# A change to a kernel

A Trainium2 kernel in Tile for eight cores. Each change is traced through the code before it is run; then its result is given, and at the end why.

## The inputs

From the reference program:

~~~python
kernel_name = 'mk_xattn_ffn_d1_seqx_r2_265ded'
~~~

The reference program's inputs, by name, type and shape, before any split over the cores:

~~~text
x: bfloat16 [2, 2048, 512]
ctx_768: bfloat16 [2, 77, 384]
L0_xattn_norm_g: bfloat16 [512]
L0_xattn_norm_b: bfloat16 [512]
L0_xattn_tnorm_g: bfloat16 [384]
L0_xattn_tnorm_b: bfloat16 [384]
L0_xattn_Wq: bfloat16 [512, 512]
L0_xattn_bq: bfloat16 [512]
L0_xattn_Wk: bfloat16 [384, 512]
L0_xattn_bk: bfloat16 [512]
L0_xattn_Wv: bfloat16 [384, 512]
L0_xattn_bv: bfloat16 [512]
L0_ffn_U1: bfloat16 [512, 128]
L0_ffn_V1: bfloat16 [128, 2048]
L0_ffn_b1: bfloat16 [2048]
L0_ffn_U2: bfloat16 [2048, 128]
L0_ffn_V2: bfloat16 [128, 512]
L0_ffn_b2: bfloat16 [512]
~~~

## The kernel

This version passes the check below.

~~~python
import ml_dtypes
import numpy as np
import concourse.bass as bass
from concourse import mybir
from concourse.libnrt import PhysicalAddress, get_dma_mask_from_physical, logical_to_physical_core_id
BF = mybir.dt.bfloat16
F32 = mybir.dt.float32
AX = mybir.AxisListType
ALU = mybir.AluOpType
AF = mybir.ActivationFunctionType
ENG = mybir.EngineType
H, HD, N, D, L = 16, 32, 77, 512, 384
EPS = 1e-5
PAIRS = 2
TOK = 256
def input_shard_spec():
    return {"x": ("core_a", ("core_b", "hbm"), None), "ctx_768": ("core_a", None, None)}
def _route(arm):
    rank = arm.logical % 8
    root = logical_to_physical_core_id((arm.logical - rank) % 128, arm.node_id_4 & 1, trn_type="TRN2")
    return rank, PhysicalAddress.from_phys(root), get_dma_mask_from_physical(arm.pa.phys % 128, root)
def _arrivals(arm):
    me = arm.pa.phys % 128
    n = 0
    for r in range(1, 8):
        src = logical_to_physical_core_id((arm.logical + r) % 128, arm.node_id_4 & 1, trn_type="TRN2")
        n += bin(get_dma_mask_from_physical(src, me)).count("1")
    return n
def _consts():
    sel = np.zeros((4, HD, 4, N), np.float32)
    for g in range(4):
        sel[:, g, g, :] = -1.0
    return np.eye(128, dtype=np.float32).astype(ml_dtypes.bfloat16), sel.reshape(128, 4 * N).astype(ml_dtypes.bfloat16)
def kernel(tc, ins, outs):
    nc = tc.nc
    out = outs[0]
    x = ins["x"]
    ctx = ins["ctx_768"]
    w = {k.replace("L0_xattn_", "").replace("L0_ffn_", "f_"): v for k, v in ins.items()}
    of = out.rearrange("b (c i p) d -> p (b c) i d", p=128, i=4)
    ident_c, sel_c = _consts()
    cst_d = nc.inline_tensor(ident_c, name="kconsts")
    sel_d = nc.inline_tensor(sel_c, name="kconsts2")
    with (
        tc.sbuf_pool(name="const", bufs=1) as cp,
        tc.sbuf_pool(name="work", bufs=2) as wp,
        tc.sbuf_pool(name="small", bufs=6) as sp,
        tc.psum_pool(name="psS", bufs=2) as ps_s,
        tc.psum_pool(name="psB", bufs=4) as ps_b,
        tc.psum_pool(name="psY", bufs=2) as ps_y,
    ):
        x_sb = [cp.tile([128, D], BF, name=f"x{i}") for i in range(4)]
        vec1 = cp.tile([22, 128], BF, name="vec1")
        vec2 = cp.tile([16, 128], BF, name="vec2")
        where = {"norm_g": (vec1, 0), "norm_b": (vec1, 4), "tnorm_g": (vec1, 8), "tnorm_b": (vec1, 11), "bq": (vec1, 14), "bk": (vec1, 18), "f_b1": (vec2, 0)}
        def load_vec(eng, nm):
            v, r = where[nm]
            n = w[nm].shape[0] // 128
            eng.dma_start(out=v[r:r + n, :], in_=w[nm].rearrange("(a b) -> a b", b=128))
        ctx_sb = cp.tile([N, L], BF, name="ctx")
        cst = cp.tile([128, 128], BF, name="cst")
        ident = cst[:]
        wk = cp.tile([128, 3, D], BF, name="wk")
        wq = cp.tile([128, 4, D], BF, name="wq")
        wv = cp.tile([128, 3, D], BF, name="wv")
        sel = cp.tile([128, 4, N], BF, name="sel")
        bv = cp.tile([1, D], BF, name="bv")
        u1 = cp.tile([128, 4, 128], BF, name="u1")
        v1 = cp.tile([128, 2048], BF, name="v1")
        u2 = cp.tile([128, 16, 128], BF, name="u2")
        v2 = cp.tile([128, D], BF, name="v2")
        b2 = cp.tile([128, D], BF, name="b2")
        zero = cp.tile([128, D], BF, name="zero")
        mhalf = cp.tile([128, 3], F32, name="mhalf")
        ones = cp.tile([1, 128], BF, name="ones")
        kT = cp.tile([128, 4, N], BF, name="kT")
        mx = [cp.tile([128, 128], BF, name=f"mx{i}") for i in range(4)]
        xnT = [cp.tile([128, 4, TOK], BF, name=f"xnT{j}") for j in range(PAIRS)]
        xh = [cp.tile([128, D], BF, name=f"xh{i}") for i in range(4)]
        qTs = [cp.tile([128, 4, TOK], BF, name=f"qT{j}") for j in range(PAIRS)]
        ch = cp.tile([N, L], BF, name="ch")
        va = cp.tile([N, H, HD + 1], BF, name="va")
        cT = cp.tile([128, 3, N], BF, name="cT")
        vcol1 = cp.tile([128, 22], F32, name="vcol1")
        vcol2 = cp.tile([128, 16], F32, name="vcol2")
        x1 = [cp.tile([128, D], BF, name=f"x1_{i}") for i in range(4)]
        xb = [cp.tile([128, D], F32, name=f"xb{i}") for i in range(4)]
        mT = [cp.tile([128, TOK], BF, name=f"mT{j}") for j in range(PAIRS)]
        eT = [cp.tile([N, H, TOK], BF, name=f"eT{j}") for j in range(PAIRS)]
        b1z = cp.tile([128, 2048], BF, name="b1z")
        onesq = cp.tile([128, 128], BF, name="onesq")
        u1c = cp.tile([128, 4, 128], BF, name="u1c")
        mean = cp.tile([128, 128], BF, name="mean")
        x1T = [cp.tile([128, 4, 128], BF, name=f"x1T{i}") for i in range(4)]
        pr = [cp.tile([128, 128], BF, name=f"pr{i}") for i in range(4)]
        pT = [cp.tile([128, 128], BF, name=f"pT{i}") for i in range(4)]
        gT = [cp.tile([128, 16, 128], BF, name=f"g{i}") for i in range(4)]
        qF = [cp.tile([128, 128], BF, name=f"qF{i}") for i in range(4)]
        obuf = [cp.tile([128, D], BF, name=f"o{i}") for i in range(4)]
        recv = [cp.tile([128, 8, D], BF, name=f"recv{i}") for i in range(4)]
        def col(nm, k):
            v, r = where[nm]
            return (vcol1 if v is vec1 else vcol2)[:, r + k:r + k + 1]
        def loads():
            sy, ac, po = nc.sync, nc.scalar, nc.gpsimd
            def xl(eng, i):
                eng.dma_start(out=x_sb[i][:], in_=x[0, i * 128:(i + 1) * 128, :])
            xl(sy, 0)
            ac.dma_start(out=ctx_sb[:], in_=ctx[0])
            xl(sy, 1)
            ac.dma_start(out=cst[:], in_=cst_d[:, :])
            load_vec(sy, "norm_g")
            load_vec(sy, "norm_b")
            load_vec(ac, "tnorm_g")
            load_vec(ac, "tnorm_b")
            load_vec(po, "bq")
            load_vec(po, "bk")
            po.dma_start(out=wk[:], in_=w["Wk"].rearrange("(k p) d -> p k d", p=128))
            sy.dma_start(out=wq[:], in_=w["Wq"].rearrange("(k p) d -> p k d", p=128))
            xl(sy, 2)
            xl(sy, 3)
            load_vec(sy, "f_b1")
            sy.dma_start(out=wv[:], in_=w["Wv"].rearrange("(k p) d -> p k d", p=128))
            sy.dma_start(out=bv[:], in_=w["bv"].rearrange("(o d) -> o d", o=1))
            sy.dma_start(out=sel[:].rearrange("p a n -> p (a n)"), in_=sel_d[:, :])
            sy.dma_start(out=u1[:], in_=w["f_U1"].rearrange("(k p) r -> p k r", p=128))
            sy.dma_start(out=v1[:], in_=w["f_V1"][:, :])
            sy.dma_start(out=b2[:], in_=w["f_b2"][:].partition_broadcast(128))
            sy.dma_start(out=u2[:], in_=w["f_U2"].rearrange("(k p) r -> p k r", p=128))
            sy.dma_start(out=v2[:], in_=w["f_V2"][:, :])
        def setup():
            nc.vector.memset(zero[:], 0.0)
            nc.vector.memset(mhalf[:], -0.5)
            nc.vector.memset(ones[:], 1.0)
            nc.vector.memset(mean[:], -1.0 / D)
            nc.vector.memset(va[:], 1.0)
            for i in range(4):
                nc.vector.memset(mx[i][:], 0.0)
        def gelu_table():
            nc.scalar.activation(dummy[:], mhalf[:, 0:1], AF.Gelu_apprx_tanh)
        dummy = cp.tile([128, 1], F32, name="dummy")
        def setup2():
            nc.scalar.activation(dummy[:], mhalf[:, 0:1], AF.Exp)
            busy(10)
        def busy(n):
            wu = ps_s.tile([128, D], F32, tag="s", name="wu")
            for r in range(n):
                nc.tensor.matmul(wu[:], lhsT=zero[:, 0:128], rhs=zero[:], start=True, stop=True)
        def ln_stats(srcs, p, ab):
            n = len(srcs)
            st = sp.tile([128, 3, 6], F32, tag="st", name="st")
            mv = sp.tile([128, 3, 2], F32, tag="mv", name="mv")
            ve = sp.tile([128, 3], F32, tag="ve", name="ve")
            rs = sp.tile([128, 3], F32, tag="rs", name="rs")
            for i, src in enumerate(srcs):
                nc.vector.bn_stats(out=st[:p[i], i, :], in_=src)
            for i in range(n):
                nc.vector.bn_aggr(out=mv[:p[i], i, :], in_=st[:p[i], i, :])
            nc.vector.tensor_scalar(ve[:p[0], 0:n], mv[:p[0], 0:n, 1], ab[0], ab[1], op0=ALU.mult, op1=ALU.add)
            nc.gpsimd.tensor_tensor(rs[:p[0], 0:n], ve[:p[0], 0:n], mhalf[:p[0], 0:n], op=ALU.pow)
            return [(mv[:p[i], i, 0:1], rs[:p[i], i:i + 1]) for i in range(n)]
        def ln_apply(dst, src, mr, eng=None):
            mu, rs = mr
            (eng or nc.vector).tensor_scalar(dst, src, mu, rs, op0=ALU.subtract, op1=ALU.mult)
        XAB = (1.0 + EPS, EPS * EPS)
        def vectors1():
            vps = ps_s.tile([128, 1024], BF, tag="s")
            nc.tensor.transpose(vps[:, 0:22], vec1[:], ident[0:22, 0:22])
            nc.vector.tensor_copy(vcol1[:], vps[:, 0:22])
        def vectors2():
            vps = ps_s.tile([128, 1024], BF, tag="s")
            nc.tensor.transpose(vps[:, 0:16], vec2[:], ident[0:16, 0:16])
            nc.scalar.copy(vcol2[:], vps[:, 0:16])
        def xT(j, act):
            for kk in range(2):
                ps = ps_y.tile([128, 4, TOK], BF, tag="y", name="xps")
                for t in range(2):
                    for k in range(2):
                        nc.tensor.transpose(ps[:, k, t * 128:(t + 1) * 128], xh[2 * j + t][:, (2 * kk + k) * 128:(2 * kk + k + 1) * 128], ident)
                for k in range(2 * kk, 2 * kk + 2):
                    if kk in act:
                        nc.scalar.activation(xnT[j][:, k, :], ps[:, k % 2, :], AF.Identity, bias=col("norm_b", k), scale=col("norm_g", k))
                    else:
                        nc.vector.tensor_scalar(xnT[j][:, k, :], ps[:, k % 2, :], col("norm_g", k), col("norm_b", k), op0=ALU.mult, op1=ALU.add)
        def q_proj(j, g, eng):
            if j == 0:
                ps = ps_b.tile([128, TOK], F32, tag="b", name="qps")
            else:
                ps = ps_y.tile([128, TOK], F32, tag="y", name="qps")
            for k in range(4):
                nc.tensor.matmul(ps[:], lhsT=wq[:, k, g * 128:(g + 1) * 128], rhs=xnT[j][:, k, :], start=(k == 0), stop=(k == 3))
            if eng is nc.scalar:
                nc.scalar.activation(qTs[j][:, g, :], ps[:], AF.Identity, bias=col("bq", g), scale=1.0)
            else:
                nc.vector.tensor_scalar(qTs[j][:, g, :], ps[:], col("bq", g), None, op0=ALU.add)
        def ctx_T():
            cps = ps_y.tile([128, 8, 128], BF, tag="y")
            for k in range(3):
                nc.tensor.transpose(cps[:, k, 0:N], ch[:, k * 128:(k + 1) * 128], ident[0:N, 0:N])
            for k in range(3):
                nc.vector.tensor_scalar(cT[:, k, :], cps[:, k, 0:N], col("tnorm_g", k), col("tnorm_b", k), op0=ALU.mult, op1=ALU.add)
        def k_proj():
            kps = ps_y.tile([128, 4, 128], F32, tag="y", name="kps")
            for g in range(4):
                for k in range(3):
                    nc.tensor.matmul(kps[:, g, 0:N], lhsT=wk[:, k, g * 128:(g + 1) * 128], rhs=cT[:, k, :], start=(k == 0), stop=(k == 2))
            nc.vector.tensor_tensor(kT[:], kps[:, :, 0:N], vcol1[:, 18:22].unsqueeze(2).broadcast_to([128, 4, N]), op=ALU.add)
        def v_proj():
            vp = ps_y.tile([128, D], F32, tag="y", name="vp")
            for k in range(3):
                nc.tensor.matmul(vp[0:N], lhsT=cT[:, k, :], rhs=wv[:, k, :], start=(k == 0), stop=False)
            nc.tensor.matmul(vp[0:N], lhsT=ones[:, 0:N], rhs=bv[:], start=False, stop=True)
            nc.vector.tensor_copy(va[:, :, 0:HD], vp[0:N].rearrange("p (h d) -> p h d", d=HD))
        def s_max(j, t, rg, warm=True):
            r = slice(HD * rg, HD * rg + HD)
            ps = ps_s.tile([128, 4, N], F32, tag="s", name="sps")
            if warm:
                nc.tensor.matmul(ps[:].rearrange("p g n -> p (g n)"), lhsT=zero[:, 0:128], rhs=zero[:, 0:4 * N], start=True, stop=True)
            for g in range(4):
                nc.tensor.matmul(ps[:, g, :], lhsT=qTs[j][r, g, t * 128:(t + 1) * 128], rhs=kT[r, g, :], start=True, stop=True)
            nc.vector.reduce_max(out=mx[2 * j + t][:, HD * rg:HD * rg + 4], in_=ps[:], axis=AX.X)
        def max_T(j):
            mp = ps_s.tile([128, 1024], BF, tag="s", name="mp")
            for t in range(2):
                nc.tensor.transpose(mp[:, t * 128:(t + 1) * 128], mx[2 * j + t][:], ident)
            nc.vector.tensor_copy(mT[j][:], mp[:, 0:TOK])
        def scores_exp(j, hf, rp):
            rgs = (2 * rp, 2 * rp + 1)
            ps = [ps_b.tile([128, 2, TOK], F32, tag="b", name="stps") for _ in rgs]
            for gi in range(2):
                g = 2 * hf + gi
                for q, rg in enumerate(rgs):
                    r = slice(HD * rg, HD * rg + HD)
                    nc.tensor.matmul(ps[q][0:N, gi, :], lhsT=kT[r, g, :], rhs=qTs[j][r, g, :], start=True, stop=False)
                for q, rg in enumerate(rgs):
                    r = slice(HD * rg, HD * rg + HD)
                    nc.tensor.matmul(ps[q][0:N, gi, :], lhsT=sel[r, g, :], rhs=mT[j][r, :], start=False, stop=True)
            ev = eT[j][:].rearrange("p (g r) t -> p g r t", r=4)
            for q, rg in enumerate(rgs):
                nc.scalar.activation(ev[:, 2 * hf:2 * hf + 2, rg, :], ps[q][0:N], AF.Exp, scale=float(1.0 / np.sqrt(HD)))
        yps = {}
        def pv(i):
            j, t = i // 2, i % 2
            pool, tg = (ps_s, "s") if i == 3 else (ps_y, "y")
            yps[i] = [pool.tile([128, 8, HD + 1], F32, tag=tg, name=f"yp{hf}") for hf in range(2)]
            for h in range(H):
                nc.tensor.matmul(yps[i][h // 8][:, h % 8, :], lhsT=eT[j][:, h, t * 128:(t + 1) * 128], rhs=va[:, h, :], start=True, stop=True)
        def recip(i):
            ri = sp.tile([128, H], F32, tag="ri", name="ri")
            for hf in range(2):
                nc.vector.reciprocal(out=ri[:, 8 * hf:8 * hf + 8].unsqueeze(2), in_=yps[i][hf][:, :, HD:HD + 1])
            return ri, wp.tile([128, H, HD], BF, tag="ys", name="ys")
        def scale(i, hf, ry):
            ri, ys = ry
            nc.vector.tensor_tensor(ys[:, 8 * hf:8 * hf + 8, :], yps[i][hf][:, :, 0:HD], ri[:, 8 * hf:8 * hf + 8].unsqueeze(2).broadcast_to([128, 8, HD]), op=ALU.mult)
        def resid(i, ry):
            nc.vector.tensor_tensor(x1[i][:], ry[1][:].rearrange("p h d -> p (h d)"), x_sb[i][:], op=ALU.add)
        def residual_bias(i):
            nc.gpsimd.tensor_tensor(xb[i][:], x1[i][:], b2[:], op=ALU.add)
        class Stats:
            def __init__(self, src):
                self.src = src
                self.st = sp.tile([128, 6], F32, tag="st1", name="st1")
                self.mv = sp.tile([128, 2], F32, tag="mv1", name="mv1")
                self.ve = sp.tile([128, 1], F32, tag="ve1", name="ve1")
                self.rs = sp.tile([128, 1], F32, tag="rs1", name="rs1")
            def bn(self):
                nc.vector.bn_stats(out=self.st[:], in_=self.src)
            def aggr(self):
                nc.vector.bn_aggr(out=self.mv[:], in_=self.st[:])
            def rstd(self):
                nc.vector.tensor_scalar(self.ve[:], self.mv[:, 1:2], 1.0, EPS, op0=ALU.mult, op1=ALU.add)
                nc.gpsimd.tensor_tensor(self.rs[:], self.ve[:], mhalf[:, 0:1], op=ALU.pow)
        hps = {}
        def center_u1():
            ps = ps_s.tile([128, 128], F32, tag="s", name="cps1")
            for k in range(4):
                nc.tensor.matmul(ps[:], lhsT=mean[:], rhs=u1[:, k, :], start=(k == 0), stop=(k == 3))
            nc.vector.tensor_tensor(u1c[:], u1[:], ps[:].unsqueeze(1).broadcast_to([128, 4, 128]), op=ALU.add)
        def x1_T(i, eng):
            pool, tg = (ps_s, "s") if i < 2 else (ps_b, "b")
            ps = pool.tile([128, 8, 128], BF, tag=tg, name="hps")
            for k in range(4):
                nc.tensor.transpose(ps[:, k, :], x1[i][:, k * 128:(k + 1) * 128], ident)
            if eng is nc.scalar:
                nc.scalar.copy(x1T[i][:], ps[:, 0:4, :])
            else:
                nc.vector.tensor_copy(x1T[i][:], ps[:, 0:4, :])
        def p_mm(i, st):
            pool, tg = (ps_s, "s") if i < 2 else (ps_b, "b")
            ps = pool.tile([128, 128], F32, tag=tg, name="pps")
            for k in range(4):
                nc.tensor.matmul(ps[:], lhsT=x1T[i][:, k, :], rhs=u1c[:, k, :], start=(k == 0), stop=(k == 3))
            nc.vector.tensor_scalar(pr[i][:], ps[:], st.rs[:], None, op0=ALU.mult)
        qps = {}
        def p_T(i):
            pool, tg = (ps_s, "s") if i < 2 else (ps_b, "b")
            ps = pool.tile([128, 1024], BF, tag=tg, name="pTp")
            nc.tensor.transpose(ps[:, 0:128], pr[i][:], ident)
            nc.vector.tensor_copy(pT[i][:], ps[:, 0:128])
        def v1_gelu(i, q, fold):
            hp = ps_b.tile([128, 4, 128], F32, tag="b", name="hp")
            for f in range(4 * q, 4 * q + 4):
                nc.tensor.matmul(hp[:, f % 4, :], lhsT=v1[:, f * 128:(f + 1) * 128], rhs=pT[i][:], start=True, stop=not fold)
                if fold:
                    nc.tensor.matmul(hp[:, f % 4, :], lhsT=b1z[:, f * 128:(f + 1) * 128], rhs=onesq[:], start=False, stop=True)
            if fold:
                nc.scalar.activation(gT[i][:, 4 * q:4 * q + 4, :], hp[:], AF.Gelu_apprx_tanh)
            else:
                for f in range(4 * q, 4 * q + 4):
                    nc.scalar.activation(gT[i][:, f, :], hp[:, f % 4, :], AF.Gelu_apprx_tanh, bias=col("f_b1", f), scale=1.0)
        def u2_mm(i, q):
            if q == 0:
                qps[i] = ps_y.tile([128, 128], F32, tag="y", name="qp")
            for f in range(4 * q, 4 * q + 4):
                nc.tensor.matmul(qps[i][:], lhsT=u2[:, f, :], rhs=gT[i][:, f, :], start=(f == 0), stop=(f == 15))
        def q_copy(i):
            nc.vector.tensor_copy(qF[i][:], qps[i][:])
        def v2_out(i):
            op = ps_s.tile([128, D], F32, tag="s", name="op")
            nc.tensor.matmul(op[:], lhsT=qF[i][:], rhs=v2[:], start=True, stop=True)
            nc.vector.tensor_tensor(obuf[i][:], op[:], xb[i][:], op=ALU.add)
        with tc.collective(replica_groups=[list(range(8))], shared_outs=[r[:] for r in recv], sems=4) as cc:
            def send(i):
                for arm in tc.SwitchCoreId([ENG.Pool, ENG.SP], n=256):
                    rank, pa, mask = _route(arm)
                    if rank != 0:
                        cc.remote_dma(recv[i][:, rank, :], obuf[i][:], remote_sem=cc.sems[i], pid=pa.pnc, routing_id=pa.rid, dma_engine_mask=mask)
                    else:
                        if i == 0:
                            cc.wait_entry_barrier(synchronizes=[r[:] for r in recv])
                        cc.wait_inc(cc.sems[i], _arrivals(arm), acquire=[recv[i][:]])
                        nc.sync.dma_start(out=of[:, 0, i], in_=obuf[i][:])
                        nc.sync.dma_start(out=of[:, 1:8, i], in_=recv[i][:, 1:8])
            with tc.manual_schedule(engines={ENG.PE, ENG.Activation, ENG.DVE, ENG.Pool, ENG.SP}):
                setup()
                loads()
                setup2()
                n = ln_stats([x_sb[0][:], x_sb[1][:]], (128, 128), XAB)
                nk = ln_stats([ctx_sb[:]], (N,), (1.0, EPS))
                ln_apply(xh[0][:], x_sb[0][:], n[0])
                ln_apply(xh[1][:], x_sb[1][:], n[1])
                vectors1()
                ln_apply(ch[:], ctx_sb[:], nk[0])
                busy(2)
                xT(0, (0,))
                ctx_T()
                busy(3)
                q_proj(0, 0, nc.scalar)
                q_proj(0, 1, nc.scalar)
                n = ln_stats([x_sb[2][:], x_sb[3][:]], (128, 128), XAB)
                nc.gpsimd.memset(onesq[:], 1.0)
                nc.gpsimd.memset(b1z[:], 0.0)
                nc.gpsimd.dma_start(out=b1z[0:1, :], in_=w["f_b1"].rearrange("(o d) -> o d", o=1))
                k_proj()
                q_proj(0, 2, nc.scalar)
                q_proj(0, 3, nc.scalar)
                ln_apply(xh[2][:], x_sb[2][:], n[0])
                ln_apply(xh[3][:], x_sb[3][:], n[1])
                s_max(0, 0, 0)
                s_max(0, 0, 1)
                xT(1, (0, 1))
                s_max(0, 0, 2)
                s_max(0, 0, 3)
                for rg in range(4):
                    s_max(0, 1, rg)
                q_proj(1, 0, nc.scalar)
                q_proj(1, 1, nc.scalar)
                max_T(0)
                q_proj(1, 2, nc.scalar)
                q_proj(1, 3, nc.vector)
                scores_exp(0, 0, 0)
                scores_exp(0, 0, 1)
                s_max(1, 0, 0)
                s_max(1, 0, 1)
                v_proj()
                scores_exp(0, 1, 0)
                s_max(1, 0, 2)
                s_max(1, 0, 3)
                scores_exp(0, 1, 1)
                center_u1()
                for rg in range(4):
                    s_max(1, 1, rg)
                pv(0)
                max_T(1)
                ra = recip(0)
                scale(0, 0, ra)
                scale(0, 1, ra)
                scores_exp(1, 0, 0)
                pv(1)
                scores_exp(1, 0, 1)
                rb = recip(1)
                resid(0, ra)
                sa = Stats(x1[0][:])
                scale(1, 0, rb)
                sa.bn()
                scale(1, 1, rb)
                sa.aggr()
                resid(1, rb)
                sa.rstd()
                x1_T(0, nc.vector)
                scores_exp(1, 1, 0)
                sb = Stats(x1[1][:])
                sb.bn()
                sb.aggr()
                sb.rstd()
                scores_exp(1, 1, 1)
                gelu_table()
                p_mm(0, sa)
                x1_T(1, nc.vector)
                p_T(0)
                p_mm(1, sb)
                vectors2()
                pv(2)
                F = (True, True, False, False)
                v1_gelu(0, 0, F[0])
                p_T(1)
                pv(3)
                v1_gelu(0, 1, F[1])
                residual_bias(0)
                rc = recip(2)
                scale(2, 0, rc)
                scale(2, 1, rc)
                resid(2, rc)
                sc = Stats(x1[2][:])
                sc.bn()
                rd = recip(3)
                sc.aggr()
                scale(3, 0, rd)
                sc.rstd()
                scale(3, 1, rd)
                residual_bias(1)
                seq = [(i, q) for i in range(4) for q in range(4)]
                for n, (i, q) in enumerate(seq):
                    u2_mm(i, q)
                    if q == 3:
                        q_copy(i)
                    if n + 2 < 16:
                        v1_gelu(*seq[n + 2], F[seq[n + 2][1]])
                    if q == 0 and i > 0:
                        v2_out(i - 1)
                        send(i - 1)
                    if n == 0:
                        x1_T(2, nc.vector)
                        resid(3, rd)
                        sd = Stats(x1[3][:])
                        sd.bn()
                        sd.aggr()
                        sd.rstd()
                        residual_bias(2)
                        residual_bias(3)
                    if n == 2:
                        p_mm(2, sc)
                    if n == 3:
                        x1_T(3, nc.vector)
                    if n == 4:
                        p_T(2)
                    if n == 6:
                        p_mm(3, sd)
                    if n == 8:
                        p_T(3)
                v2_out(3)
                send(3)
~~~

## The check

Each version is built for the chip and then run in the instruction-level simulator with its race detector on. The run must end, and the outputs must be finite and agree with the reference within bounds. A version can fail by a data race, a semaphore race, a deadlock, NaN or inf, wrong values, a read of memory that it has not written, or a refusal by the build. The simulator fills memory that was never written with NaN and refuses most reads of bytes that still belong to an earlier tile. Tile gives a tile its slot at its first write; tiles of one tag take their slots in the order in which the code first writes them, while other ready work may be reordered; a deadlock over slots is found when the kernel is built.

## Change 1, to the kernel above

~~~diff
--- before.py
+++ after.py
@@ -50,9 +50,9 @@
         tc.psum_pool(name="psY", bufs=2) as ps_y,
     ):
         x_sb = [cp.tile([128, D], BF, name=f"x{i}") for i in range(4)]
-        vec1 = cp.tile([22, 128], BF, name="vec1")
-        vec2 = cp.tile([16, 128], BF, name="vec2")
-        where = {"norm_g": (vec1, 0), "norm_b": (vec1, 4), "tnorm_g": (vec1, 8), "tnorm_b": (vec1, 11), "bq": (vec1, 14), "bk": (vec1, 18), "f_b1": (vec2, 0)}
+        vec1 = cp.tile([18, 128], BF, name="vec1")
+        vec2 = cp.tile([20, 128], BF, name="vec2")
+        where = {"norm_g": (vec1, 0), "norm_b": (vec1, 4), "tnorm_g": (vec1, 8), "tnorm_b": (vec1, 11), "bq": (vec1, 14), "bk": (vec2, 16), "f_b1": (vec2, 0)}
         def load_vec(eng, nm):
             v, r = where[nm]
             n = w[nm].shape[0] // 128
@@ -72,6 +72,7 @@
         b2 = cp.tile([128, D], BF, name="b2")
         zero = cp.tile([128, D], BF, name="zero")
         mhalf = cp.tile([128, 3], F32, name="mhalf")
+        mone = cp.tile([128, 1], F32, name="mone")
         ones = cp.tile([1, 128], BF, name="ones")
         kT = cp.tile([128, 4, N], BF, name="kT")
         mx = [cp.tile([128, 128], BF, name=f"mx{i}") for i in range(4)]
@@ -81,8 +82,8 @@
         ch = cp.tile([N, L], BF, name="ch")
         va = cp.tile([N, H, HD + 1], BF, name="va")
         cT = cp.tile([128, 3, N], BF, name="cT")
-        vcol1 = cp.tile([128, 22], F32, name="vcol1")
-        vcol2 = cp.tile([128, 16], F32, name="vcol2")
+        vcol1 = cp.tile([128, 18], F32, name="vcol1")
+        vcol2 = cp.tile([128, 20], F32, name="vcol2")
         x1 = [cp.tile([128, D], BF, name=f"x1_{i}") for i in range(4)]
         xb = [cp.tile([128, D], F32, name=f"xb{i}") for i in range(4)]
         mT = [cp.tile([128, TOK], BF, name=f"mT{j}") for j in range(PAIRS)]
@@ -114,12 +115,12 @@
             load_vec(ac, "tnorm_g")
             load_vec(ac, "tnorm_b")
             load_vec(po, "bq")
-            load_vec(po, "bk")
             po.dma_start(out=wk[:], in_=w["Wk"].rearrange("(k p) d -> p k d", p=128))
             sy.dma_start(out=wq[:], in_=w["Wq"].rearrange("(k p) d -> p k d", p=128))
+            load_vec(sy, "bk")
+            load_vec(sy, "f_b1")
             xl(sy, 2)
             xl(sy, 3)
-            load_vec(sy, "f_b1")
             sy.dma_start(out=wv[:], in_=w["Wv"].rearrange("(k p) d -> p k d", p=128))
             sy.dma_start(out=bv[:], in_=w["bv"].rearrange("(o d) -> o d", o=1))
             sy.dma_start(out=sel[:].rearrange("p a n -> p (a n)"), in_=sel_d[:, :])
@@ -132,6 +133,7 @@
             nc.vector.memset(zero[:], 0.0)
             nc.vector.memset(mhalf[:], -0.5)
             nc.vector.memset(ones[:], 1.0)
+            nc.vector.memset(mone[:], -1.0)
             nc.vector.memset(mean[:], -1.0 / D)
             nc.vector.memset(va[:], 1.0)
             for i in range(4):
@@ -142,8 +144,8 @@
         def setup2():
             nc.scalar.activation(dummy[:], mhalf[:, 0:1], AF.Exp)
             busy(10)
-        def busy(n):
-            wu = ps_s.tile([128, D], F32, tag="s", name="wu")
+        def busy(n, late=False):
+            wu = ps_b.tile([128, D], F32, tag="b", name="wu") if late else ps_s.tile([128, D], F32, tag="s", name="wu")
             for r in range(n):
                 nc.tensor.matmul(wu[:], lhsT=zero[:, 0:128], rhs=zero[:], start=True, stop=True)
         def ln_stats(srcs, p, ab):
@@ -162,15 +164,21 @@
         def ln_apply(dst, src, mr, eng=None):
             mu, rs = mr
             (eng or nc.vector).tensor_scalar(dst, src, mu, rs, op0=ALU.subtract, op1=ALU.mult)
+        def ln_apply_act(dst, src, mr):
+            mu, rs = mr
+            nb = sp.tile([128, 1], F32, tag="nb", name="nb")
+            nc.gpsimd.tensor_tensor(nb[:], mu, rs, op=ALU.mult)
+            nc.gpsimd.tensor_tensor(nb[:], nb[:], mone[:], op=ALU.mult)
+            nc.scalar.activation(dst, src, AF.Identity, bias=nb[:], scale=rs)
         XAB = (1.0 + EPS, EPS * EPS)
         def vectors1():
             vps = ps_s.tile([128, 1024], BF, tag="s")
-            nc.tensor.transpose(vps[:, 0:22], vec1[:], ident[0:22, 0:22])
-            nc.vector.tensor_copy(vcol1[:], vps[:, 0:22])
+            nc.tensor.transpose(vps[:, 0:18], vec1[:], ident[0:18, 0:18])
+            nc.vector.tensor_copy(vcol1[:], vps[:, 0:18])
         def vectors2():
             vps = ps_s.tile([128, 1024], BF, tag="s")
-            nc.tensor.transpose(vps[:, 0:16], vec2[:], ident[0:16, 0:16])
-            nc.scalar.copy(vcol2[:], vps[:, 0:16])
+            nc.tensor.transpose(vps[:, 0:20], vec2[:], ident[0:20, 0:20])
+            nc.vector.tensor_copy(vcol2[:], vps[:, 0:20])
         def xT(j, act):
             for kk in range(2):
                 ps = ps_y.tile([128, 4, TOK], BF, tag="y", name="xps")
@@ -183,7 +191,7 @@
                     else:
                         nc.vector.tensor_scalar(xnT[j][:, k, :], ps[:, k % 2, :], col("norm_g", k), col("norm_b", k), op0=ALU.mult, op1=ALU.add)
         def q_proj(j, g, eng):
-            if j == 0:
+            if j == 0 or g >= 2:
                 ps = ps_b.tile([128, TOK], F32, tag="b", name="qps")
             else:
                 ps = ps_y.tile([128, TOK], F32, tag="y", name="qps")
@@ -194,28 +202,26 @@
             else:
                 nc.vector.tensor_scalar(qTs[j][:, g, :], ps[:], col("bq", g), None, op0=ALU.add)
         def ctx_T():
-            cps = ps_y.tile([128, 8, 128], BF, tag="y")
+            cps = ps_s.tile([128, 8, 128], BF, tag="s")
             for k in range(3):
                 nc.tensor.transpose(cps[:, k, 0:N], ch[:, k * 128:(k + 1) * 128], ident[0:N, 0:N])
             for k in range(3):
                 nc.vector.tensor_scalar(cT[:, k, :], cps[:, k, 0:N], col("tnorm_g", k), col("tnorm_b", k), op0=ALU.mult, op1=ALU.add)
         def k_proj():
-            kps = ps_y.tile([128, 4, 128], F32, tag="y", name="kps")
+            kps = ps_s.tile([128, 4, 128], F32, tag="s", name="kps")
             for g in range(4):
                 for k in range(3):
                     nc.tensor.matmul(kps[:, g, 0:N], lhsT=wk[:, k, g * 128:(g + 1) * 128], rhs=cT[:, k, :], start=(k == 0), stop=(k == 2))
-            nc.vector.tensor_tensor(kT[:], kps[:, :, 0:N], vcol1[:, 18:22].unsqueeze(2).broadcast_to([128, 4, N]), op=ALU.add)
+            nc.vector.tensor_tensor(kT[:], kps[:, :, 0:N], vcol2[:, 16:20].unsqueeze(2).broadcast_to([128, 4, N]), op=ALU.add)
         def v_proj():
-            vp = ps_y.tile([128, D], F32, tag="y", name="vp")
+            vp = ps_b.tile([128, D], F32, tag="b", name="vp")
             for k in range(3):
                 nc.tensor.matmul(vp[0:N], lhsT=cT[:, k, :], rhs=wv[:, k, :], start=(k == 0), stop=False)
             nc.tensor.matmul(vp[0:N], lhsT=ones[:, 0:N], rhs=bv[:], start=False, stop=True)
             nc.vector.tensor_copy(va[:, :, 0:HD], vp[0:N].rearrange("p (h d) -> p h d", d=HD))
-        def s_max(j, t, rg, warm=True):
+        def s_max(j, t, rg):
             r = slice(HD * rg, HD * rg + HD)
             ps = ps_s.tile([128, 4, N], F32, tag="s", name="sps")
-            if warm:
-                nc.tensor.matmul(ps[:].rearrange("p g n -> p (g n)"), lhsT=zero[:, 0:128], rhs=zero[:, 0:4 * N], start=True, stop=True)
             for g in range(4):
                 nc.tensor.matmul(ps[:, g, :], lhsT=qTs[j][r, g, t * 128:(t + 1) * 128], rhs=kT[r, g, :], start=True, stop=True)
             nc.vector.reduce_max(out=mx[2 * j + t][:, HD * rg:HD * rg + 4], in_=ps[:], axis=AX.X)
@@ -241,7 +247,7 @@
         yps = {}
         def pv(i):
             j, t = i // 2, i % 2
-            pool, tg = (ps_s, "s") if i == 3 else (ps_y, "y")
+            pool, tg = (ps_s, "s") if i % 2 else (ps_y, "y")
             yps[i] = [pool.tile([128, 8, HD + 1], F32, tag=tg, name=f"yp{hf}") for hf in range(2)]
             for h in range(H):
                 nc.tensor.matmul(yps[i][h // 8][:, h % 8, :], lhsT=eT[j][:, h, t * 128:(t + 1) * 128], rhs=va[:, h, :], start=True, stop=True)
@@ -278,7 +284,7 @@
                 nc.tensor.matmul(ps[:], lhsT=mean[:], rhs=u1[:, k, :], start=(k == 0), stop=(k == 3))
             nc.vector.tensor_tensor(u1c[:], u1[:], ps[:].unsqueeze(1).broadcast_to([128, 4, 128]), op=ALU.add)
         def x1_T(i, eng):
-            pool, tg = (ps_s, "s") if i < 2 else (ps_b, "b")
+            pool, tg = (ps_y, "y") if i < 2 else (ps_b, "b")
             ps = pool.tile([128, 8, 128], BF, tag=tg, name="hps")
             for k in range(4):
                 nc.tensor.transpose(ps[:, k, :], x1[i][:, k * 128:(k + 1) * 128], ident)
@@ -294,7 +300,7 @@
             nc.vector.tensor_scalar(pr[i][:], ps[:], st.rs[:], None, op0=ALU.mult)
         qps = {}
         def p_T(i):
-            pool, tg = (ps_s, "s") if i < 2 else (ps_b, "b")
+            pool, tg = (ps_y, "y") if i < 2 else (ps_b, "b")
             ps = pool.tile([128, 1024], BF, tag=tg, name="pTp")
             nc.tensor.transpose(ps[:, 0:128], pr[i][:], ident)
             nc.vector.tensor_copy(pT[i][:], ps[:, 0:128])
@@ -349,38 +355,45 @@
                 q_proj(0, 0, nc.scalar)
                 q_proj(0, 1, nc.scalar)
                 n = ln_stats([x_sb[2][:], x_sb[3][:]], (128, 128), XAB)
+                vectors2()
+                k_proj()
+                q_proj(0, 2, nc.scalar)
+                q_proj(0, 3, nc.scalar)
+                ln_apply_act(xh[2][:], x_sb[2][:], n[0])
+                ln_apply_act(xh[3][:], x_sb[3][:], n[1])
                 nc.gpsimd.memset(onesq[:], 1.0)
                 nc.gpsimd.memset(b1z[:], 0.0)
                 nc.gpsimd.dma_start(out=b1z[0:1, :], in_=w["f_b1"].rearrange("(o d) -> o d", o=1))
-                k_proj()
-                q_proj(0, 2, nc.scalar)
-                q_proj(0, 3, nc.scalar)
-                ln_apply(xh[2][:], x_sb[2][:], n[0])
-                ln_apply(xh[3][:], x_sb[3][:], n[1])
                 s_max(0, 0, 0)
                 s_max(0, 0, 1)
-                xT(1, (0, 1))
+                busy(1, True)
                 s_max(0, 0, 2)
                 s_max(0, 0, 3)
-                for rg in range(4):
-                    s_max(0, 1, rg)
+                xT(1, (0, 1))
+                s_max(0, 1, 0)
+                v_proj()
+                s_max(0, 1, 1)
+                s_max(0, 1, 2)
+                busy(1, True)
+                s_max(0, 1, 3)
                 q_proj(1, 0, nc.scalar)
+                max_T(0)
                 q_proj(1, 1, nc.scalar)
-                max_T(0)
-                q_proj(1, 2, nc.scalar)
+                q_proj(1, 2, nc.vector)
                 q_proj(1, 3, nc.vector)
                 scores_exp(0, 0, 0)
                 scores_exp(0, 0, 1)
+                center_u1()
                 s_max(1, 0, 0)
                 s_max(1, 0, 1)
-                v_proj()
+                s_max(1, 0, 2)
                 scores_exp(0, 1, 0)
-                s_max(1, 0, 2)
                 s_max(1, 0, 3)
+                s_max(1, 1, 0)
                 scores_exp(0, 1, 1)
-                center_u1()
-                for rg in range(4):
-                    s_max(1, 1, rg)
+                s_max(1, 1, 1)
+                s_max(1, 1, 2)
+                s_max(1, 1, 3)
                 pv(0)
                 max_T(1)
                 ra = recip(0)
@@ -392,35 +405,34 @@
                 rb = recip(1)
                 resid(0, ra)
                 sa = Stats(x1[0][:])
+                sa.bn()
                 scale(1, 0, rb)
-                sa.bn()
+                sa.aggr()
                 scale(1, 1, rb)
-                sa.aggr()
-                resid(1, rb)
                 sa.rstd()
                 x1_T(0, nc.vector)
                 scores_exp(1, 1, 0)
+                resid(1, rb)
                 sb = Stats(x1[1][:])
                 sb.bn()
                 sb.aggr()
                 sb.rstd()
+                p_mm(0, sa)
                 scores_exp(1, 1, 1)
                 gelu_table()
-                p_mm(0, sa)
                 x1_T(1, nc.vector)
                 p_T(0)
                 p_mm(1, sb)
-                vectors2()
                 pv(2)
                 F = (True, True, False, False)
                 v1_gelu(0, 0, F[0])
-                p_T(1)
                 pv(3)
                 v1_gelu(0, 1, F[1])
                 residual_bias(0)
                 rc = recip(2)
                 scale(2, 0, rc)
                 scale(2, 1, rc)
+                p_T(1)
                 resid(2, rc)
                 sc = Stats(x1[2][:])
                 sc.bn()
~~~

### Trace

1. The diff, in order.
- `vec1` 22→18 rows and `vec2` 16→20 rows; `bk` moves to `(vec2, 16)`. `vcol1`/`vcol2` become 18 and 20 columns.
- New `mone` [128,1] F32 with a memset of -1.0.
- `bk` and `f_b1` loads go to the SP queue after `wq`.
- `busy(n, late)` may use tag "b".
- New `ln_apply_act`: two Pool multiplies and one ScalarE Identity, tag "nb".
- `vectors1`/`vectors2` sizes change; `vectors2` evacuates on VectorE and moves before `k_proj`.
- `q_proj` with j=1, g≥2 goes to "b"; `ctx_T` and `k_proj` go to "s"; `v_proj` goes to "b".
- The zeroing matmul leaves `s_max`.
- `pv(1)` goes to "s"; `x1_T` and `p_T` for i<2 go to "y".
- The main sequence is reordered: `v_proj`, `center_u1`, `p_mm(0)`, `p_T(1)`, `resid(1, rb)`, the `s_max` calls and the Pool memsets move.

2. Vector rows. `vec1` has norm_g 0-3, norm_b 4-7, tnorm_g 8-10, tnorm_b 11-13 and bq 14-17, which is 18 rows. `vec2` has f_b1 0-15 (2048/128) and bk 16-19, which is 20. `vectors1` transposes with `ident[0:18, 0:18]`, `vectors2` with `ident[0:20, 0:20]`. Both output counts are even, so the two-slot bf16 transpose write, as the Trainium skill's PSUM page gives it, has no unpaired last element. `k_proj` reads `vcol2[:, 16:20]`, exactly bk. Does any use of `vcol1[:, 18:22]` remain? The only one was in `k_proj`, and it was replaced.

3. Is `vcol2` written before its first read? The order is `vectors2()`, then `k_proj()`, and `tensor_copy(vcol2...)` precedes the `kT` add on VectorE. The gelu bias `col("f_b1", f)` reads it much later. Both loads of `vec2` are on SP and wait for nothing computed, so PE merely waits for them.

4. `ln_apply_act`. nb = mu·rs, then nb·(-1), and the activation gives x·rs − mu·rs, which equals (x−mu)·rs. `mone` is written in `setup()` first. The Pool operands are all SBUF. The in-place second multiply reads, on each Pool core, its own partitions, so the cross-core hazard does not arise. Scale and bias are [128,1] F32, the same form that `xT` gives ScalarE. "nb" has six slots and two tiles. Order across engines: VectorE stats, Pool pow, Pool multiplies, ScalarE; nothing in that chain waits on later work. The memsets of `onesq` and `b1z` now follow on Pool, and their first reader is `v1_gelu(0, 0, True)`, much later.

5. Tag "s", two slots, first part: wu, vectors1, wu, cps (ctx_T), wu, vectors2, kps, then sps tiles. VectorE reads in the order vcol1, ch, cT, stats, vcol2, kT, reduce_max; this matches the PE order. cps, vectors2 and kps each take a slot of a wu, whose matmuls precede on PE, or of an earlier tile, whose reads stand earlier in that VectorE order. No VectorE instruction waits on a PE instruction behind a blocked one.

6. Does removing the zeroing matmul leave unwritten elements or stale bits? `s_max` writes `ps[:, g, :]` for g=0..3, all 4×77 columns, each one matmul with `start=True`. A later start clears the bank's bits but keeps data, and no group accumulates further. `reduce_max` reads only these columns. No wait belonged to the removed matmul that the next ones lack: the tile's first write now carries the slot wait. Each tile uses a single row group; between sps tiles of different row groups in one slot stands a `reduce_max`.

7. Tag "b", four slots: q00, q01, q02, q03, wu, vp, wu, q12, q13, then score pairs. In rotation these are 0,1,2,3,0,1,2,3,0, and scores (1,2), (3,0). q00-q03 are released by ScalarE, vp and q12, q13 by VectorE. wu has no reader; a score tile follows it in bank 2. Could a row-group matmul overtake the full-array one? The Trainium skill's TensorE page says matmuls start and complete in program order, and the PSUM page's hazard between two TensorE writes is between different row tiles of one tiling mode, whereas wu uses all 128 rows. That leaves no collision here.

8. `v_proj` moves up after `s_max(0, 1, 0)`. It reads `cT`, `wv`, `ones`, `bv`; all have writers earlier in the code. Its `va` copy follows the memset of `va` to 1.0, leaving column HD as ones. `pv(0)` comes later. `center_u1` reads `mean` and `u1`, and `u1c` is complete before `p_mm(0)`.

9. Tag "y", two slots: xps×2, xps×2, q10, q11, yp0×2, x1_T(0), x1_T(1), p_T(0), yp2×2, p_T(1), qps. Is x1_T(0) able to start? It needs `yps[0]` free: `scale(0,0)` and `scale(0,1)` are earlier on VectorE. p_T(0) reuses x1_T(0)'s slot after its copy. `pv(2)` needs the copies of x1_T(1) and p_T(0), both ahead of any VectorE wait on `pv(2)`.

10. The suspicious place: p_T(1) now follows `pv(2)` in "y", with both slots held. Its slot comes free by `recip(2)` and `scale(2, 0)`, which stand before p_T(1) in the code; VectorE therefore does not sit at p_T(1)'s copy first. Those need `pv(2)` on PE, which precedes. PE between them runs v1_gelu(0,0), pv(3), v1_gelu(0,1), none of which reads `pT[1]`. qps[0] then takes the slot freed by `scale(2, 1)`. The first use of `pT[1]` is seq[4], issued at n=2. No cycle.

11. Tag "s", second part: max_T(1), yp1×2, p_mm(0), p_mm(1), yp3×2, op. yp1 waits for the last reduce_max and the mT copy, both ahead of `recip(0)`. p_mm(0) needs `recip(1)` and `scale(1,0)`, and p_mm(1) `scale(1,1)`; these precede on VectorE. p_mm(0)'s read of `sa.rs` follows the Pool pow of `sa.rstd()`. yp3 waits for the two `pr` writes, which come before `recip(2)`. v2_out(0) at n=4 follows scale(3,1).

12. Remaining order. `resid(1, rb)` comes after both halves of `scale(1, ·)` and before `sb.bn()`. `sa.bn()` follows `resid(0, ra)`. "ys" has two slots: the third is first written by `scale(2,0)`, after `resid(0)`. max_T(0) stands after all eight j=0 `s_max` calls. xT(1) follows the ScalarE writes of `xh[2]`, `xh[3]`. The send loop is untouched.

13. Weighing. No fault was found in values, slots or first writes. The riskiest new access is p_T(1)'s write into a "y" bank held by `yps[2]`; the preceding `scale(2, 0, rc)` line closes it. Next comes the moved bk bias, closed by `vectors2()` standing before `k_proj()`. The forecast is a pass.

Verdict before the run: it passes the check (chance of passing: 90 in 100).

### Result

The version passed the check.

## Why change 1 passed

A near version deadlocked:

~~~text
concourse.bass_interp.DeadlockException: Deadlock detected!
Tile pTp_772 (needed by I-773, InstMatmult from kernel.py::305) is waiting for a slot of tag 's' of pool 'psS' (bufs=2); all of that tag's slots are held by yp0_737, yp1_738.
If the tiles on a line above must be live at the same time, raise bufs= for their tag or give some of them another tag.
Core 0, ins I-774, InstTensorCopy from kernel.py::306 deadlocked waiting for instruction I-773, InstMatmult from kernel.py::305 to complete in instruction I-774
Core 0, ins I-775, InstTensorTensor from kernel.py::263 deadlocked waiting for instruction I-774, InstTensorCopy from kernel.py::306 to start in instruction I-775
[cut]
~~~

From that version to this one:

~~~diff
--- before.py
+++ after.py
@@ -301,5 +301,5 @@
         qps = {}
         def p_T(i):
-            pool, tg = (ps_s, "s") if i < 2 else (ps_b, "b")
+            pool, tg = (ps_y, "y") if i < 2 else (ps_b, "b")
             ps = pool.tile([128, 1024], BF, tag=tg, name="pTp")
             nc.tensor.transpose(ps[:, 0:128], pr[i][:], ident)
~~~

The tightest place is `p_T(1)`, now placed after `pv(3)`. By then both slots of "s" hold `yps[3]`, written by `pv(3)`. They are released only by `recip(3)` and `scale(3, ...)`, which follow `p_T(1)`'s copy on VectorE.

`pool, tg = (ps_y, "y") if i < 2 else (ps_b, "b")` in `p_T` avoids that. The "y" slots then hold `yps[2]`, and `rc = recip(2)`, `scale(2, 0, rc)` and `scale(2, 1, rc)` all precede `p_T(1)`, so a slot comes free.

The near version used `(ps_s, "s")` there. Its message says that `pTp_772` waits for a slot of tag 's' held by `yp0_737, yp1_738`. These are the two tiles of `pv(3)`: the only other `yp` tiles in that tag are those of `pv(1)`, and `p_mm(0)` and `p_T(0)` had already taken their slots. I-774, the copy, waits for I-773, the transpose. I-775, the tensor_tensor of `resid(2, rc)`, which follows `p_T(1)` in the code, sits behind I-774, and so do the reads that would free the slots: a cycle.

The rule comes from the message and the code: where `tc.manual_schedule` fixes an engine's order, as here, a slot's release must not stand on that engine behind an instruction that needs that slot. The Trainium skill's TensorE page gives VectorE as strict FIFO. The near version's deadlock over slots was found when the kernel was built.

The trace in hindsight. The forecast was right. Step 10 decided it: it singled out `p_T(1)` after `pv(2)` and closed it by `recip(2)` and `scale(2, 0)` standing earlier on VectorE, which is why the near version's cycle is absent. Recounted: "y" goes x1_T(0), x1_T(1), p_T(0), yp2 twice, p_T(1), qps; "s" goes yp1 twice, p_mm(0), p_mm(1), yp3 twice, op; `pT[1]` is first used at n=2. No step's conclusion is false here, but the "s" list of step 5 is incomplete: the tiles of `max_T(0)` and `center_u1` also take slots of "s" among the sps tiles, and each is read on VectorE in code order, so nothing blocks. The result settles, for the checker, the slot orders of steps 5, 7, 9 and 11 and the moved bk bias of step 3. Step 7's argument about matmul order for chip collisions is not run on a chip.

To carry over. When a change moves a tile to another pool tag or past another tile's first write, list who holds that tag's slots then, and check that the reads freeing one precede the moved tile's evacuation on the same in-order engine.
